# A change to a kernel

A Trainium2 kernel in raw Bass. Each change is traced through the code before it is run; then its result is given, and at the end why.

## The inputs

From the reference program:

~~~python
kernel_name = 'mk_pixart_seq_d4_seqx_r8_2205f4'
~~~

The reference program's inputs, by name, type and shape:

~~~text
x: float32 [32, 128, 128]
cond_1024: float32 [32, 128]
ctx_1024: float32 [32, 77, 128]
mask_BxS2_bf1: bool [32, 77]
mask_SxS_bk0: bool [128, 128]
L0_xcond_adaLN_W: float32 [128, 1152]
L0_xcond_adaLN_b: float32 [1152]
L0_xcond_norm1_w: float32 [128]
L0_xcond_qkv_W: float32 [128, 384]
L0_xcond_attn_out_W: float32 [128, 128]
L0_xcond_normc_w: float32 [128]
L0_xcond_cq_W: float32 [128, 128]
L0_xcond_ck_W: float32 [128, 128]
L0_xcond_cv_W: float32 [128, 128]
L0_xcond_co_W: float32 [128, 128]
L0_xcond_norm2_w: float32 [128]
L0_xcond_mlp_W1: float32 [128, 512]
L0_xcond_mlp_b1: float32 [512]
L0_xcond_mlp_W2: float32 [512, 128]
L0_xcond_mlp_b2: float32 [128]
L1_xcond_ln_gamma: float32 [128]
L1_xcond_ln_beta: float32 [128]
L1_xcond_Wq: float32 [128, 128]
L1_xcond_Wk: float32 [128, 128]
L1_xcond_Wv: float32 [128, 128]
L1_xcond_router_W: float32 [384, 3]
L1_xcond_router_b: float32 [3]
L1_xcond_e_w1: float32 [3, 384, 256]
L1_xcond_e_b1: float32 [3, 256]
L1_xcond_e_w2: float32 [3, 256, 128]
L1_xcond_e_b2: float32 [3, 128]
L1_xcond_gate_w1: float32 [384, 128]
L1_xcond_gate_b1: float32 [128]
L1_xcond_gate_w2: float32 [128, 128]
L1_xcond_gate_b2: float32 [128]
L1_xcond_out_w: float32 [128, 128]
L1_xcond_out_b: float32 [128]
L2_xcond_Wq: float32 [128, 128]
L2_xcond_bq: float32 [128]
L2_xcond_Wkv: float32 [128, 256]
L2_xcond_bkv: float32 [256]
L2_xcond_Wp: float32 [128, 128]
L2_xcond_bp: float32 [128]
L2_xcond_Wss_q: float32 [128, 256]
L2_xcond_bss_q: float32 [256]
L2_xcond_Wss_kv: float32 [128, 256]
L2_xcond_bss_kv: float32 [256]
L3_xcond_ln1_g: float32 [128]
L3_xcond_ln1_b: float32 [128]
L3_xcond_aff1_w: float32 [128, 256]
L3_xcond_aff1_b: float32 [256]
L3_xcond_ln2_g: float32 [128]
L3_xcond_ln2_b: float32 [128]
L3_xcond_aff2_w: float32 [128, 256]
L3_xcond_aff2_b: float32 [256]
L3_xcond_sa_qw: float32 [128, 128]
L3_xcond_sa_qb: float32 [128]
L3_xcond_sa_kw: float32 [128, 128]
L3_xcond_sa_kb: float32 [128]
L3_xcond_sa_vw: float32 [128, 128]
L3_xcond_sa_vb: float32 [128]
L3_xcond_sa_ow: float32 [128, 128]
L3_xcond_sa_ob: float32 [128]
L3_xcond_ca_qw: float32 [128, 128]
L3_xcond_ca_qb: float32 [128]
L3_xcond_ca_kw: float32 [128, 128]
L3_xcond_ca_kb: float32 [128]
L3_xcond_ca_vw: float32 [128, 128]
L3_xcond_ca_vb: float32 [128]
L3_xcond_ca_ow: float32 [128, 128]
L3_xcond_ca_ob: float32 [128]
L3_xcond_ffn_w1: float32 [128, 512]
L3_xcond_ffn_b1: float32 [512]
L3_xcond_ffn_w2: float32 [512, 128]
L3_xcond_ffn_b2: float32 [128]
~~~

## The kernel

This version passes the check below. Parts that the changes do not touch are left out, as marked.

~~~python
from contextlib import ExitStack
import numpy as np
import concourse.bass as bass
from concourse import mybir
F32 = mybir.dt.float32
F32R = mybir.dt.float32r
BF16 = mybir.dt.bfloat16
U8 = mybir.dt.uint8
U32 = mybir.dt.uint32
ALU = mybir.AluOpType
ACT = mybir.ActivationFunctionType
AX_X = mybir.AxisListType.X
B, S, D = 32, 128, 128
NH, HD = 16, 8
NG, NJ, TILE = 4, 4, 32
SK = 77
NE, RH, DFF = 3, 256, 512
EPS = 1e-5
HEAD_SCALE = float(HD) ** -0.5
L1_SCALE = float(D) ** -0.5
MASKED = -(2.0 ** 96)
QUAD = 4
# ... lines 23 to 49 left out
PHASES = [(0, 2 * NB), (2 * NB, NQ)]
# ... lines 51 to 53 left out
        self.engine, self.met = engine, {}
    def wait_ge(self, sem, value):
        if value > self.met.get(id(sem), 0):
            self.engine.wait_ge(sem, value)
            self.met[id(sem)] = value
# ... lines 59 to 61 left out
        self.rope = name == "l0"
        self.gated = name in ("l0", "l0c")
        self.wq, self.wk, self.wv, self.wo = (f"{name}_{s}" for s in "qkvo")
LAYERS = [Layer("l0", 0, S, "qk"), Layer("l0c", NB, SK, "kv"),
          Layer("l2", 2 * NB, SK, None), Layer("l3s", 3 * NB, S, None), Layer("l3c", 4 * NB, SK, None)]
def layer_of(q):
    return LAYERS[q // NB]
class Norm:
    def __init__(self, index, k, slot, kind, q):
        self.index, self.k, self.slot, self.kind, self.q, self.c = index, k, slot, kind, q, q % NB
        self.family = int(kind in ("l2k", "l0m", "l3f"))
        self.n = SK if kind == "l2k" else S
        self.cols = QUAD * self.n
def norms():
    found = []
    for phase, (lo, hi) in enumerate(PHASES):
# ... lines 78 to 87 left out
    for i, (_, slot, kind, q) in enumerate(found):
        family = int(kind in ("l2k", "l0m", "l3f"))
# ... lines 90 to 98 left out
def slots_of(it):
    n, (lo, hi) = it.index - A_NORMS, (4 * q for q in PHASES[it.q >= 2 * NB])
# ... lines 101 to 103 left out
    if last < lo + 3 or it.slot > hi:
        at = [last] * QUAD
    elif it.family:
        at = [last - 1, last - 1, last, last]
    elif last < 4 * NB:
# ... lines 109 to 115 stand in the diff
    for slot_ in sorted(set(stats_)):
        seqs_ = [s_ for s_ in range(QUAD) if stats_[s_] == slot_]
# ... lines 118 to 126 stand in the diff
FOLDS = ["l2", "l3s", "l3c"]
def gate_uses():
# ... lines 129 to 133 left out
def build(nc, a, out_x):
    with ExitStack() as ctx:
        def sb(name, shape, dt=F32):
            return ctx.enter_context(nc.sbuf_tensor(name, shape, dt))
        def psum(name, shape):
            return ctx.enter_context(nc.psum_tensor(name, shape, F32))
        def sem(name):
            return ctx.enter_context(nc.semaphore(name))
# ... lines 142 to 147 left out
        for group in (EARLY, LATE):
            at = 0
# ... lines 150 to 152 left out
        W = {}
        for p, items in PACKS:
            at = 0
# ... lines 156 to 158 left out
        ident = W["ident"]
        condT = W["condT"]
        rows_bc = sb("rows_bc", [128, len(ROWS), D])
        R = {name: rows_bc[:, k, :] for k, name in enumerate(ROWS)}
        mask_qk = sb("mask_qk", [128, 2 * NG * S // 4], U32)
        mask_kv = sb("mask_kv", [B, SK], U8)
        l0mod = sb("l0mod", [128, 9, B])
        l0A = [sb(f"l0A{i}", [128, B]) for i in range(3)]
        live4, dead4 = sb("live4", [128, NG]), sb("dead4", [128, NG])
        neg_qk, neg_kq = sb("neg_qk", [128, NG, S], BF16), sb("neg_kq", [128, NG, S], BF16)
        ident_bf, ones_bf = sb("ident_bf", [128, 128], BF16), sb("ones_bf", [128, 128], BF16)
        cos_live, sin_live = sb("cos_live", [128, 2, S]), sb("sin_live", [128, 2, S])
        select = sb("select", [128, QUAD, S], BF16)
        mk, lift_b, neg_bk = (sb(name, [B, SK]) for name in ("mk", "lift_b", "neg_bk"))
        live_b, dead_b = sb("live_b", [B, 1]), sb("dead_b", [B, 1])
        neg_bk_bf = sb("neg_bk_bf", [B, SK], BF16)
# ... lines 175 to 181 stand in the diff
        xkn = [shared[:, i * QUAD * SK:(i + 1) * QUAD * SK] for i in range(3)]
        ctx_tok = [shared[:, 3 * QUAD * SK + i * QUAD * D:3 * QUAD * SK + (i + 1) * QUAD * D] for i in range(3)]
# ... lines 184 to 193 left out
        rot = [sb(f"rot{i}", [128, QUAD * S]) for i in range(2)]
# ... lines 195 to 197 left out
        VCOLS = QUAD * NH * TILE
# ... lines 199 to 207 left out
        scores = psum("scores", [128, NG, 512])
        row_scores = psum("row_scores", [128, 2, 512])
        quad_bank, av_bank = psum("quads", [128, 512]), psum("weighed", [128, 512])
        banks = [scores[:, j, :] for j in range(NG)] + [row_scores[:, j, :] for j in range(2)] + [quad_bank[:, :], av_bank[:, :]]
        weighed_cols, max_cols = slice(0, 2 * S), slice(2 * S, 3 * S)
        ld = {key: sem("ld_" + key) for key in ["mask_qk", "mask_kv", "ctx", "neg_row", "rows", "gate_rows"]
              + [p_ for p_, _ in PACKS] + [f"x{c}" for c in range(NB)]
              + [f"g{i}" for i in range(2)] + ["ctx_first"] + [f"ctx_tok{i}" for i in range(3)]}
        pack_of = {name: p_ for p_, items in PACKS for name, _ in items}
# ... lines 217 to 227 stand in the diff
        negmax_turned, max_rounded, max_split, nblk_done = (sem(s) for s in ("negmax_turned", "max_rounded", "max_split", "nblk_done"))
        scores_done, shifted, exp_done, av_done = sem("scores_done"), sem("shifted"), sem("exp_done"), sem("av_done")
        nat_done, rden_done, attn_done = sem("nat_done"), sem("rden_done"), sem("attn_done")
        attnT_done, wo_done, wo_read = sem("attnT_done"), sem("wo_done"), sem("wo_read")
        x_gated, x_summed, x_biased, ffn_biased = sem("x_gated"), sem("x_summed"), sem("x_biased"), sem("ffn_biased")
        mlp_in, mlp_act, mlp_out, mlp_read, mlp_delta, mlp_added = (
            sem("mlp_" + s) for s in ("in", "act", "out", "read", "delta", "added"))
# ... lines 235 to 246 left out
        ffn_in, ffn_act, ffn_out, ffn_x = sem("ffn_in"), sem("ffn_act"), sem("ffn_out"), sem("ffn_x")
        l2mod = {n: sb(n + "_mod", [128, 2, B]) for n in MODS}
        l2A = {n: sb(n + "A", [128, B]) for n in MODS}
        l3B = {n: sb(n + "B", [128, B]) for n in ("l3_1", "l3_2")}
        silu_c = sb("silu_c", [128, B])
        def affine(it):
# ... lines 253 to 259 stand in the diff
            n = {"l3s": "l3_1", "l3f": "l3_2"}[it.kind]
            return l2A[n][:, seqs], l3B[n][:, seqs], mod_done, 2 * len(MODS)
# ... lines 262 to 273 left out
        def by_seq(t):
            return t.rearrange("p (b s) -> p b s", b=QUAD)
        def kv_source(q):
            layer, c = layer_of(q), q % NB
            if layer.name in ("l0c", "l3c"):
                return quad(ctxT, c)
            return xkn[c % 3] if layer.name == "l2" else xn[q % 3]
# ... lines 281 to 311 left out
            return t - 4 * hi - 5 if 0 <= t - 4 * hi - 5 < FOLDING else None
# ... lines 313 to 318 stand in the diff
            return scores[:, 1, :] if it.family else quad_bank[:, :]
        def out_bank(q):
            return scores[:, 1, :] if q + 2 in (2 * NB, 2 * NB + 1, NQ, NQ + 1) else quad_bank[:, :]
# ... lines 322 to 331 left out
        mask_f, mask_rc = p[0][:, 0:8, :], [p[0][:, NG * i:NG * (i + 1), :] for i in range(2)]
        lift_rc = [p[0][:, 8 + NG * i:8 + NG * (i + 1), :] for i in range(2)]
        live32, dead_bc = p[1][0:TILE, 6, :], p[1][:, 7, :]
        gates, gate_rows = p[1][0:B, 0:3, :], p[1][0:B, 3:6, :]
# ... lines 336 to 365 left out
        def tensor_program(e):
            w = Waits(e)
            def spread_live():
                w.wait_ge(ld["const"], 16)
                w.wait_ge(dve_setup, DVE_AT["live32"])
                e.matmul(av_bank[:, 0:S], W["ones"][0:TILE, :], live32, start=True, stop=True).then_inc(pe_setup, 1)
            def modulate(chunks):
# ... lines 373 to 379 stand in the diff
                w.wait_ge(dve_setup, DVE_AT["live_diag"])
                for i in range(3):
                    at = (3 * i + 2) * D
                    e.matmul(av_bank[0:B, i * D:(i + 1) * D], condT, W["l0_ada"][:, at:at + D], start=True, stop=True)
                e.transpose(av_bank[0:SK, 3 * D:3 * D + B], neg_bk[:, :], ident[0:B, 0:B])
                e.matmul(av_bank[:, 3 * D + B:3 * D + 2 * B], W["ones"][0:B, :], live_diag[:, :], start=True,
                         stop=True).then_inc(pe_setup, 1)
            def keep_busy(times, bank):
# ... lines 388 to 398 stand in the diff
                    mm = e.transpose(turned_bank(it)[:, s * it.n:(s + 1) * it.n], xh[it.family][0:it.n, s, :],
                                     ident[0:it.n, 0:it.n])
# ... lines 401 to 412 left out
            def project_q(q, seqs=slice(0, QUAD)):
                layer = layer_of(q)
                at = slice(seqs.start * S, seqs.stop * S)
# ... lines 416 to 418 left out
                if seqs.stop == QUAD:
                    mm.then_inc(proj_q, 1)
            def project_k(q, seqs=slice(0, QUAD)):
                layer = layer_of(q)
                at = slice(seqs.start * layer.nk, seqs.stop * layer.nk)
                if layer.name == "l2":
# ... lines 425 to 435 stand in the diff
                mm.then_inc(proj_v, 1)
            def project_out(q):
# ... lines 438 to 440 left out
                                  W[layer_of(q).wo], start=True, stop=True)
# ... lines 442 to 448 stand in the diff
                        at = slice(TILE * (2 * h + i), TILE * (2 * h + i + 1))
                        for c in range(NG):
                            mm = e.matmul(row_banks(n, h)[TILE * c:TILE * (c + 1), i, :], ident_bf[at, at],
                                          neg_qk[at, c, :].unsqueeze(1).to_broadcast([TILE, NJ, S]), start=opens,
                                          stop=not opens, skip_group_check=True, tile_position=(TILE * (2 * h + i), TILE * c))
                    if not opens:
                        mm.then_inc(rows_done, 1)
            def rows(n, h):
# ... lines 457 to 460 left out
                w.wait_ge(qr_done, q + 1)
# ... lines 462 to 467 stand in the diff
                        e.matmul(row_banks(n, h)[:, i, 0:cols], ones_bf[TILE * g:TILE * g + 1, :],
                                 neg_row[TILE * g:TILE * g + 1, b:b + 1, :].to_broadcast([1, NJ, SK]),
                                 start=True, stop=False, skip_group_check=True, tile_position=(TILE * g, 0))
                for i in range(2):
                    at = slice(TILE * (2 * h + i), TILE * (2 * h + i + 1))
                    mm = e.matmul(row_banks(n, h)[:, i, 0:cols], qr[q % 3][at, s * S:(s + 1) * S], kblk_r[n % 2][at, 0:cols],
                                  start=layer.mask is None or masked_after, stop=not masked_after, skip_group_check=True,
                                  tile_position=(TILE * (2 * h + i), 0))
# ... lines 476 to 488 stand in the diff
                            e.matmul(scores[TILE * c:TILE * (c + 1), g, :], ident_bf[at, at],
                                     neg_kq[at, c, :].unsqueeze(1).to_broadcast([TILE, NJ, S]), start=True, stop=False,
                                     skip_group_check=True, tile_position=(TILE * g, TILE * c))
            def exact(n):
# ... lines 493 to 495 left out
                ready, value = k_ready(q)
                w.wait_ge(ready, value)
                w.wait_ge(qblk_done, n + 1)
                for g in range(NG):
                    at = slice(TILE * g, TILE * (g + 1))
                    mm = e.matmul(scores[0:nk, g, :], k_of[q % 3][at, s * nk:(s + 1) * nk], qblk[n % 2][at, :],
                                  start=layer.mask != "qk", stop=False, skip_group_check=True,
                                  tile_position=(TILE * g, 0))
                mm.then_inc(scores_done, 1)
            def shift(n):
# ... lines 506 to 512 stand in the diff
                                  skip_group_check=True, tile_position=(TILE * g, 0))
                    if g % 2:
                        mm.then_inc(shifted, 1)
            def weigh(n):
# ... lines 517 to 521 left out
                for g in range(NG):
                    i2, i1 = divmod(g, 2)
                    for j in range(NJ):
                        at = q % 2 * VCOLS + (s * NH + g * NJ + j) * TILE + (0 if i1 else 16)
# ... lines 526 to 549 left out
            def attention(phase, first=-16, last=None):
                lo, hi = PHASES[phase]
                end = 4 * hi + TAIL if last is None else 4 * lo + last
                jobs, quads, norm_at = range(4 * lo, 4 * hi), range(lo, hi), NORM_AT[phase]
                def scores_read(t):
                    qi, cl = divmod(t, QUAD)
                    if t in norm_at and norm_at[t].family:
                        w.wait_ge(ln_scaled, norm_at[t].index + 1)
                    if cl == 2 and qi - 2 in quads and qi >= hi:
                        w.wait_ge(wo_read, qi - 1)
                    if cl == 2 and qi + 1 in quads:
# ... lines 561 to 567 stand in the diff
                            w.wait_ge(k_done, qi + 2 - NB + 1)
                    if cl == 1 and qi + 3 in quads and layer_of(qi + 3).name == "l3c":
                        w.wait_ge(raw_done, (qi + 3) % NB + 1)
                    if t in norm_at and not norm_at[t].family:
                        w.wait_ge(ln_scaled, norm_at[t].index + 1)
# ... lines 573 to 590 left out
                def quad_work(t, qi, cl):
                    early = max(min(2 * t + 1, 8 * hi), 8 * lo)
                    if cl == 2 and qi + 1 in quads:
                        w.wait_ge(exp_done, early)
                        project_v(qi + 1)
# ... lines 596 to 605 stand in the diff
                    if t in norm_at and not norm_at[t].family:
                        turn_normed(norm_at[t])
# ... lines 608 to 612 left out
                for t in range(4 * lo + first, end):
# ... lines 614 to 625 left out
                    if t in jobs:
                        exact(t)
# ... lines 628 to 635 stand in the diff
                        mask_rows(t + 6, 0, False)
                        if cl == 3 and qi + 1 in quads:
# ... lines 638 to 642 left out
                    else:
                        if t - 1 in jobs:
# ... lines 645 to 653 stand in the diff
                    if masked and cl == 2 and qi + 1 in quads:
# ... lines 655 to 664 stand in the diff
                        second_layer(phase, second_layer_at(t, hi), hi)
                    if phase == 0 and folding_at(t, hi) is not None:
                        fold_weights(folding_at(t, hi))
            def first_prototypes(slot):
# ... lines 669 to 685 left out
            def hidden_layer(c, k):
                n = HIDDEN * c + k
                bank = hidden_banks[n % 3]
                w.wait_ge(h_z, n - 2)
                w.wait_ge(r_evT, c + 1)
                for part, src in ((0, nx[c % 2]), (1, evT[c % 2][:, :])):
                    at = part * NE * RH + (k - 1) * 128
# ... lines 693 to 695 left out
            def expert_mix(c, s):
                n = QUAD * c + s
                bank = (last_mix_banks if c == NB - 1 else mix_banks)[n % 2]
# ... lines 699 to 869 left out
        def vector_program(e):
            w = Waits(e)
            def take_stats(it, seqs):
# ... lines 873 to 877 left out
                w.wait_ge(ln_bn[f], QUAD * it.k + seqs[-1] + 1)
                w.wait_ge(ln_xhat, BEFORE2[it.index] + 1)
                for s in seqs:
# ... lines 881 to 887 stand in the diff
                e.tensor_reduce(live4[:, :], mask_rc[0], AX_X, ALU.max).then_inc(dve_setup, 1)
                w.wait_ge(dve_setup, DVE_AT["live4"])
                e.tensor_tensor(live32.rearrange("p (c s) -> p c s", c=NG), ident[0:TILE, 0:TILE].unsqueeze(1).to_broadcast([TILE, NG, TILE]),
                                live4[0:TILE, :].unsqueeze(2).to_broadcast([TILE, NG, TILE]), ALU.mult).then_inc(dve_setup, 1)
            def setup_rope():
# ... lines 893 to 909 stand in the diff
                e.tensor_tensor(lift_rc[0], mask_rc[0], dead4[:, :].unsqueeze(2).to_broadcast([128, NG, S]),
                                ALU.max).then_inc(dve_setup, 1)
                w.wait_ge(dve_setup, DVE_AT["lift_rows"])
                e.tensor_scalar(neg_qk[:, :, :], lift_rc[0], -1.0, -MASKED, ALU.add, ALU.mult).then_inc(dve_setup, 1)
# ... lines 914 to 924 stand in the diff
                w.wait_ge(dve_setup, DVE_AT["mk"])
                e.tensor_reduce(live_b[:, :], mk[:, :], AX_X, ALU.max).then_inc(dve_setup, 1)
                w.wait_ge(dve_setup, DVE_AT["live_b"])
                e.tensor_scalar(dead_b[:, :], live_b[:, :], -1.0, 1.0, ALU.mult, ALU.add).then_inc(dve_setup, 1)
                w.wait_ge(dve_setup, DVE_AT["dead_b"])
                e.tensor_scalar(lift_b[:, :], mk[:, :], dead_b[:, 0:1], -1.0, ALU.max, ALU.add).then_inc(dve_setup, 1)
                w.wait_ge(dve_setup, DVE_AT["lift_b"])
                e.tensor_scalar(neg_bk[:, :], lift_b[:, :], -MASKED, None, ALU.mult).then_inc(dve_setup, 1)
                w.wait_ge(dve_setup, DVE_AT["neg_bk"])
                e.tensor_copy(neg_bk_bf[:, :], neg_bk[:, :]).then_inc(dve_setup, 1)
                e.tensor_scalar(live_diag[:, :], ident[0:B, 0:B], live_b[:, 0:1], None, ALU.mult).then_inc(dve_setup, 1)
            def setup_gates():
                w.wait_ge(pe_setup, PE_AT["kv"])
                w.wait_ge(ld["gate_rows"], 16)
                e.tensor_tensor(gates, av_bank[0:B, 0:3 * D].rearrange("p (g d) -> p g d", g=3), gate_rows,
                                ALU.add).then_inc(dve_setup, 1)
# ... lines 941 to 946 stand in the diff
                scale, _, ready, value = affine(it)
                w.wait_ge(ready, value)
                w.wait_ge(ln_turned, it.index + 1)
                w.wait_ge(ln_done, it.index)
                e.tensor_tensor(by_seq(hat[:, 0:it.cols]), by_seq(turned_bank(it)[:, 0:it.cols]),
                                scale.unsqueeze(2).to_broadcast([128, QUAD, it.n]), ALU.mult).then_inc(ln_scaled, 1)
            def rotate(q, which):
# ... lines 954 to 966 stand in the diff
                w.wait_ge(qblk_done, 4 * (q - 3) + 4)
                w.wait_ge(qr_done, q - 2)
                e.tensor_scalar(q_of[q % 3], quad_bank[:, :], W[layer.name + "_qb"], None, ALU.add).then_inc(q_done, 1)
# ... lines 970 to 1046 left out
                    e.tensor_scalar(b2_in[:, k, :], W["ones"], W["l1_b2"][:, k:k + 1], None, ALU.mult)
# ... lines 1048 to 1108 left out
            def attention(phase, first=-16, last=None):
# ... lines 1110 to 1124 left out
                for t in range(4 * lo + first, end):
# ... lines 1126 to 1165 left out
                    if cl == 3 and qi + 3 in quads and not layer_of(qi + 3).rope and not q_by_act(qi + 3):
                        take_q(qi + 3)
# ... lines 1168 to 1184 stand in the diff
                            softmax_divide(0)
                        if t == 4 * hi + 17:
# ... lines 1187 to 1305 left out
                        e.tensor_scalar(vb_rows[k], W["ones"], W[n + "_vb"], None, ALU.mult).then_inc(bias_in, 1)
# ... lines 1307 to 1317 left out
            attention(1, -4)
# ... lines 1319 to 1324 stand in the diff
                w.wait_ge(ln_rstd[f], it.k)
                w.wait_ge(pool_setup, 1)
                e.activation(logv[f][0:it.n, :], mv[f][i][0:it.n, :, 1], ACT.Ln, bias=eps_col[0:it.n, 0:1]).then_inc(ln_log[f], 1)
                w.wait_ge(ln_log[f], it.k + 1)
                w.wait_ge(ln_xhat, BEFORE2[it.index] + 1)
                e.activation(rst[f][i][0:it.n, :], logv[f][0:it.n, :], ACT.Exp, scale=-0.5).then_inc(ln_rstd[f], 1)
# ... lines 1331 to 1337 left out
            def round_q(q):
                ready, value = q_ready(q)
# ... lines 1340 to 1342 left out
            def take_k(q):
# ... lines 1344 to 1348 left out
                if layer.mask == "kv":
                    done = e.copy(k_of[q % 3][:, 0:cols], quad_bank[:, 0:cols])
                else:
                    done = e.activation(k_of[q % 3][:, 0:cols], quad_bank[:, 0:cols], ACT.Identity,
                                        bias=W[layer.name + "_kb"])
# ... lines 1354 to 1424 left out
            def attention(phase, first=-16, last=None):
                lo, hi = PHASES[phase]
                end = 4 * hi + TAIL if last is None else 4 * lo + last
                jobs, quads, norm_at = range(4 * lo, 4 * hi), range(lo, hi), NORM_AT[phase]
                for t in range(4 * lo + first, end):
# ... lines 1430 to 1444 left out
                    if cl == 1 and qi + 3 in quads and layer_of(qi + 3).name == "l3c":
# ... lines 1446 to 1451 stand in the diff
                        take_q(qi + 3)
                    if phase == 0 and last is None:
# ... lines 1454 to 1456 left out
            def mlp_hidden(phase, c, hi):
                func, bias, in_done, out_done, act_done = (
                    (ACT.Gelu_apprx_tanh, "l0_b1", mlp_in, mlp_out, mlp_act), (ACT.Gelu, "l3_b1", ffn_in, ffn_out, ffn_act))[phase]
                w.wait_ge(scores_done, 4 * hi)
                for f in range(4):
# ... lines 1462 to 1467 stand in the diff
                w.wait_ge(h_z, HIDDEN * c + k + 1)
                e.activation(hidden[c % 2][k], hidden[c % 2][k], ACT.Silu).then_inc(h_done, 1)
            def gate_sigmoid(c):
                w.wait_ge(g_z, c + 1)
                w.wait_ge(d_added, c - 1)
                e.activation(gate_sig[c % 2], gate_z, ACT.Tanh, scale=0.5).then_inc(g_tanh, 1)
# ... lines 1474 to 1515 left out
        def pool_program(e):
            w = Waits(e)
            def prepare_values():
                e.memset(v[:, :], 0.0).then_inc(pool_zeroed, 1)
            def place_ones(times):
                w.wait_ge(pool_zeroed, times)
# ... lines 1522 to 1527 stand in the diff
            w.wait_ge(ld["const"], 16)
            def spread_q(n):
                q, s = divmod(n, QUAD)
                ready, value = q_ready(q)
                w.wait_ge(ready, value)
# ... lines 1533 to 1536 left out
            def spread_k(n):
                q, s = divmod(n, QUAD)
                nk = layer_of(q).nk
                ready, value = k_ready(q)
                w.wait_ge(ready, value)
                w.wait_ge(rows_done, 2 * n - 2)
                e.tensor_tensor(kblk_r[n % 2][:, 0:NJ * nk].rearrange("p (j k) -> p j k", j=NJ),
                                k_of[q % 3][:, s * nk:(s + 1) * nk].unsqueeze(1).to_broadcast([128, NJ, nk]),
                                W["own_head"].unsqueeze(2).to_broadcast([128, NJ, nk]), ALU.mult).then_inc(kblk_r_done, 1)
            def add_rotated(q, which):
                dst = (q_of, k_of)[which][q % 3]
# ... lines 1548 to 1554 stand in the diff
                w.wait_ge(ln_rstd[f], it.k + 1)
                w.wait_ge(ln_turned, BEFORE[it.index] + 1)
# ... lines 1557 to 1559 left out
                w.wait_ge(ln_centred, it.index + 1)
                e.tensor_tensor(hat_x, hat_x, rst[f][i][0:it.n, :].unsqueeze(2).to_broadcast([it.n, QUAD, D]),
                                ALU.mult).then_inc(ln_xhat, 1)
            def shift_normed(it):
                _, shift, ready, value = affine(it)
# ... lines 1565 to 1586 left out
            def add_out(q):
# ... lines 1588 to 1590 left out
                e.tensor_tensor(xs, xs, gated[q % 2][:, :], ALU.add).then_inc(x_summed, 1)
            def attention(phase, first=-16, last=None):
                lo, hi = PHASES[phase]
                end = 4 * hi + TAIL if last is None else 4 * lo + last
                jobs, quads, norm_at = range(4 * lo, 4 * hi), range(lo, hi), NORM_AT[phase]
                for t in range(4 * lo + first, end):
# ... lines 1597 to 1605 stand in the diff
                    if t - 2 in jobs:
                        normalise(t - 2)
# ... lines 1608 to 1730 left out
    ident = np.eye(128, dtype=np.float32)
# ... lines 1732 to 1741 left out
    slot_rows = (row % 16 // NJ == np.arange(QUAD)).astype(np.float32)
# ... lines 1743 to 1758 left out
    wq, wk, wv = (z("L0", "qkv_W")[:, c * D:(c + 1) * D] for c in range(3))
# ... lines 1760 to 1763 left out
    for layer, n, names in (("L0", "l0", ("mlp_W1", "mlp_b1", "mlp_W2", "mlp_b2")),
                            ("L3", "l3", ("ffn_w1", "ffn_b1", "ffn_w2", "ffn_b2"))):
# ... lines 1766 to 1814 left out
~~~

## The check

Each version is built for the chip and then run in the instruction-level simulator with its race detector on. The run must end, and the outputs must be finite and agree with the reference within bounds. A version can fail by a data race, a semaphore race, a deadlock, NaN or inf, wrong values, a read of memory that it has not written, or a refusal by the build. The simulator fills memory that was never written with NaN and refuses most reads of bytes that still belong to an earlier tile. The race detector takes semaphore waits and drains, with what follows from them, as order. Queue order serves between TensorE's matmuls and transposes, except in the row-tile case below; on another engine it does not order a compute instruction's write after an earlier compute instruction's read, whatever the distance. It also counts as data races, when nothing orders them, two engines on one PSUM bank and 32-partition quadrant, reads included; two matmuls from different row tiles of one tiling mode into one bank and quadrant; and two Pool instructions in which different Q7 cores both read or both write the same 16 partitions, the cores being counted from each operand's start partition. A wait on an engine's compute instruction covers its earlier compute instructions. Most reads of SBUF or PSUM bytes last written under another tensor's name are refused, padding included.

## Change 1, to the kernel above

~~~diff
--- before.py
+++ after.py
@@ -109,7 +109,7 @@
         at = [last - 1, last - 1, last, last]
     else:
         at = [last - 2, last - 1, last, last] if it.kind == "l2" else [last - 2, last, last, last]
-    return at, it.slot - (1 if it.family else 2), it.slot - 1
+    return at, it.slot - (1 if it.family else 2), it.slot - (2 if it.index == 1 else 1)
 STATS_AT, ROOT_AT, XHAT_AT = ({} for _ in range(3))
 for it_ in NORMS:
     stats_, root_, xhat_ = slots_of(it_)
@@ -118,9 +118,11 @@
         STATS_AT.setdefault((it_.q >= 2 * NB, slot_), []).append((it_, seqs_))
     ROOT_AT.setdefault((it_.q >= 2 * NB, root_), []).append(it_)
     XHAT_AT.setdefault((it_.q >= 2 * NB, xhat_), []).append(it_)
-DVE_SETUP = ["ident_bf", "mask_f", "live4", "live32", "cos0", "cos1", "sin0", "sin1", "dead_bc", "l0mod0", "l0A0",
-             "dead4", "lift_rows", "neg_qk", "mk", "live_b", "dead_b", "lift_b", "neg_bk", "neg_bk_bf", "live_diag",
-             "l0mod1", "l0A1", "l0A2", "select", "ones_bf", "lift_cols", "neg_kq", "gates", "neg_kb", "live_bc", "l0A1_live", "l0mod_live"]
+DVE_SETUP = ["mask_f", "live4", "live32", "cos0", "sin0", "dead_bc", "l0mod0", "l0A0",
+             "mk", "live_b", "dead_b", "lift_b", "neg_bk", "neg_bk_bf", "live_diag", "dead4", "lift_rows", "neg_qk",
+             "gates", "neg_kb", "live_bc", "l0A1_live", "l0mod_live", "lift_cols"]
+ACT_SETUP = ["cos1", "sin1", "ident_bf", "select", "ones_bf", "l0mod1", "l0A1", "l0A2", "neg_kq"]
+ACT_AT = {name: k + 1 for k, name in enumerate(ACT_SETUP)}
 DVE_AT = {name: k + 1 for k, name in enumerate(DVE_SETUP)}
 PE_AT = {"live": 1, "ada0": 2, "ada1": 3, "kv": 4}
 MODS = ["l2q", "l2k", "l3_1", "l3_2"]
@@ -175,7 +177,7 @@
         neg_kb = sb("neg_kb", [SK, B])
         live_diag = sb("live_diag", [B, B])
         live_bc = sb("live_bc", [128, B])
-        eps_col, half_col = sb("eps_col", [128, 1]), sb("half_col", [128, 1])
+        eps_col, half_col, masked_col = (sb(name, [128, 1]) for name in ("eps_col", "half_col", "masked_col"))
         shared = sb("shared", [128, 3 * QUAD * SK + 3 * QUAD * D])
         neg_row = shared[:, 0:B * SK // 2].bitcast(BF16).rearrange("p (b k) -> p b k", b=B)
         g_bc = [shared[:, B * SK // 2 + i * QUAD * D:B * SK // 2 + (i + 1) * QUAD * D] for i in range(2)]
@@ -217,11 +219,11 @@
         stored, gates_stored = sem("stored"), sem("gates_stored")
         def L(name):
             return ld[pack_of[name]]
-        dve_setup, pe_setup, pool_setup, pool_zeroed = sem("dve_setup"), sem("pe_setup"), sem("pool_setup"), sem("pool_zeroed")
+        dve_setup, pe_setup, act_setup, pool_setup, pool_zeroed = (sem(s) for s in ("dve_setup", "pe_setup", "act_setup", "pool_setup", "pool_zeroed"))
         ln_bn, ln_stats, ln_log, ln_rstd = ([sem(f"{s}{f}") for f in range(2)] for s in ("ln_bn", "ln_stats", "ln_log", "ln_rstd"))
         ln_centred, ln_xhat, ln_turned, ln_scaled, ln_done = sem("ln_centred"), sem("ln_xhat"), sem("ln_turned"), sem("ln_scaled"), sem("ln_done")
         raw_turned, raw_done = sem("raw_turned"), sem("raw_done")
-        proj_q, proj_k, proj_v, rope_turned = sem("proj_q"), sem("proj_k"), sem("proj_v"), sem("rope_turned")
+        proj_q, proj_k, proj_v, rope_first, rope_turned = (sem(s) for s in ("proj_q", "proj_k", "proj_v", "rope_first", "rope_turned"))
         rope_half, rope_done, q_done, k_done = sem("rope_half"), sem("rope_done"), sem("q_done"), sem("k_done")
         qr_done, v_done, qblk_done, kblk_r_done = sem("qr_done"), sem("v_done"), sem("qblk_done"), sem("kblk_r_done")
         rows_in, rows_done, max_done = sem("rows_in"), sem("rows_done"), sem("max_done")
@@ -253,7 +255,8 @@
             seqs = slice(it.c * QUAD, (it.c + 1) * QUAD)
             if it.kind in ("l0", "l0c", "l0m"):
                 i = ("l0", "l0c", "l0m").index(it.kind)
-                return l0A[i][:, seqs], l0mod[:, 3 * i, seqs], dve_setup, DVE_AT["l0mod_live" if i == 1 else f"l0A{i}"]
+                ready, value = ((dve_setup, DVE_AT["l0A0"]), (dve_setup, DVE_AT["l0mod_live"]), (act_setup, ACT_AT["l0A2"]))[i]
+                return l0A[i][:, seqs], l0mod[:, 3 * i, seqs], ready, value
             if it.kind in ("l2k", "l2"):
                 n = {"l2k": "l2k", "l2": "l2q"}[it.kind]
                 return l2A[n][:, seqs], l2mod[n][:, 1, seqs], mod_done, 2 * len(MODS)
@@ -313,6 +316,12 @@
         def second_layer_at(t, hi):
             c, rest = divmod(t - 4 * hi - 3, 2)
             return c if rest == 0 and 0 <= c < NB else None
+        def k_bank(q):
+            return quad_bank[:, :] if q else scores[:, 1, :]
+        def rope_by_pool(q, which):
+            return layer_of(q).rope and (q, which) != (0, 1)
+        def mod_bank(c):
+            return row_scores[:, 1, :] if c < 2 else scores[:, 0, :]
         def q_ready(q):
             return (rope_done, 2 * q + 1) if layer_of(q).rope else (q_done, q - NB + 1)
         def turned_bank(it):
@@ -373,7 +382,7 @@
                 w.wait_ge(ld["w_ada"], 16)
                 w.wait_ge(ld["cond"], 16)
                 for c in chunks:
-                    mm = e.matmul(row_scores[:, 1, c * B:(c + 1) * B], W["l0_ada"][:, c * 128:(c + 1) * 128], condT,
+                    mm = e.matmul(mod_bank(c)[:, c * B:(c + 1) * B], W["l0_ada"][:, c * 128:(c + 1) * 128], condT,
                                   start=True, stop=True)
                 mm.then_inc(pe_setup, 1)
             def gates_and_context():
@@ -388,11 +397,10 @@
                 for _ in range(times):
                     e.matmul(bank, ident, W["ones"], start=True, stop=True)
             w.wait_ge(ld["const"], 16)
-            keep_busy(7, scores[:, 2, 0:128])
+            keep_busy(4, scores[:, 2, 0:128])
             spread_live()
             keep_busy(3, scores[:, 2, 0:128])
             modulate(range(2))
-            keep_busy(3, scores[:, 2, 0:128])
             def turn_normed(it):
                 w.wait_ge(ln_xhat, it.index + 1)
                 for s in range(QUAD):
@@ -425,11 +433,12 @@
                     w.wait_ge(ln_done, NORM_OF["l2k", q].index + 1)
                 elif layer.name in ("l0c", "l3c"):
                     w.wait_ge(ld["ctx"], 16)
-                mm = e.matmul(quad_bank[:, at], W[layer.wk], kv_source(q)[:, at], start=True, stop=True)
+                mm = e.matmul(k_bank(q)[:, at], W[layer.wk], kv_source(q)[:, at], start=True, stop=True)
                 if seqs.stop == QUAD:
                     mm.then_inc(proj_k, 1)
             def project_v(q):
                 layer = layer_of(q)
+                w.wait_ge(act_setup, ACT_AT["l0mod1"])
                 for s in range(QUAD):
                     mm = e.matmul(scores[0:layer.nk, 0, s * D:(s + 1) * D],
                                   kv_source(q)[:, s * layer.nk:(s + 1) * layer.nk], W[layer.wv], start=True, stop=True)
@@ -442,7 +451,8 @@
                 mm.then_inc(wo_done, 1)
             def mask_rows(n, h, opens):
                 if layer_of(n // QUAD).mask == "qk":
-                    w.wait_ge(dve_setup, DVE_AT["l0mod1"])
+                    w.wait_ge(dve_setup, DVE_AT["neg_qk"])
+                    w.wait_ge(act_setup, ACT_AT["ident_bf"])
                     if opens:
                         w.wait_ge(*row_banks_read(n, h))
                     for i in range(2):
@@ -462,6 +472,7 @@
                 w.wait_ge(*row_banks_read(n, h))
                 if layer.mask == "kv":
                     w.wait_ge(ld["neg_row"], 64)
+                    w.wait_ge(act_setup, ACT_AT["ones_bf"])
                     b = n % B
                     for i in range(2):
                         g = 2 * h + i
@@ -476,13 +487,13 @@
                 mm.then_inc(rows_in if masked_after else rows_done, 1)
             def turn_max(q):
                 w.wait_ge(max_split, q + 1)
-                w.wait_ge(dve_setup, DVE_AT["ident_bf"])
+                w.wait_ge(act_setup, ACT_AT["ident_bf"])
                 e.matmul(av_bank[:, max_cols], max_parts[:, :, :, :].rearrange("p g h c -> p (g h c)"), ident_bf[:, :],
                          start=True, stop=True).then_inc(negmax_turned, 1)
             def mask_scores(n):
                 if layer_of(n // QUAD).mask == "qk":
                     w.wait_ge(exp_done, 2 * n)
-                    w.wait_ge(dve_setup, DVE_AT["neg_kq"])
+                    w.wait_ge(act_setup, ACT_AT["neg_kq"])
                     for c in range(NG):
                         for g in range(NG):
                             at = slice(TILE * g, TILE * (g + 1))
@@ -506,7 +517,7 @@
                 q, s = divmod(n, QUAD)
                 nk = layer_of(q).nk
                 w.wait_ge(nblk_done, q + 1)
-                w.wait_ge(dve_setup, DVE_AT["select"])
+                w.wait_ge(act_setup, ACT_AT["select"])
                 for g in range(NG):
                     at = slice(TILE * g, TILE * (g + 1))
                     mm = e.matmul(scores[0:nk, g, :], select[at, s, 0:nk], nblk[q % 2][at, :], start=False, stop=True,
@@ -561,7 +572,7 @@
                         w.wait_ge(v_done, qi + 2)
                 def quads_read(t):
                     qi, cl = divmod(t, QUAD)
-                    if cl == 0 and qi + 2 in quads:
+                    if cl == 0 and qi + 2 in quads and qi + 2 != 0:
                         if layer_of(qi + 2).rope:
                             w.wait_ge(rope_half, 4 * (qi + 2) + 4)
                         else:
@@ -596,10 +607,12 @@
                     if t in norm_at and norm_at[t].family:
                         w.wait_ge(exp_done, early)
                         turn_normed(norm_at[t])
+                    if t == -2 * QUAD:
+                        project_k(0)
                     for back in range(1, QUAD + 1):
                         quads_read(t - back)
                     rest = slice(2 if is_wide(t) else 0, QUAD)
-                    if cl == 0 and qi + 2 in quads:
+                    if cl == 0 and qi + 2 in quads and t != -2 * QUAD:
                         project_k(qi + 2, rest)
                     if cl == 1 and qi + 3 in quads and layer_of(qi + 3).name == "l3c":
                         turn_x(qi + 3)
@@ -628,8 +641,6 @@
                         shift(t)
                     if is_wide(t):
                         quad_ahead(qi, cl)
-                    if t == 4 * lo - 7 and phase == 0:
-                        keep_busy(5, scores[:, 2, 0:128])
                     if t + 6 in jobs:
                         rows(t + 6, 0)
                     if masked:
@@ -645,9 +656,8 @@
                             weigh(t - 1)
                         if t + 6 in jobs:
                             mask_rows(t + 6, 0, False)
-                        if phase == 0 and -6 <= t < 0:
-                            w.wait_ge(dve_setup, len(DVE_SETUP) if t > -3 else DVE_AT["dead_bc"])
-                            keep_busy(3, av_bank[:, 0:128])
+                        if t in (-6, -4, -3):
+                            keep_busy(3, scores[:, 0, 0:128])
                         if cl == 3 and qi + 1 in quads:
                             turn_max(qi + 1)
                         quad_work(t, qi, cl)
@@ -655,10 +665,13 @@
                         turn_max(qi + 1)
                     if phase == 0 and last is None:
                         first_prototypes(t - 4 * hi)
-                    if t == -10:
+                    if t == -11:
                         modulate(range(2, 9))
-                    if t == -3:
+                    if t == -8:
                         gates_and_context()
+                    if t == -7:
+                        w.wait_ge(act_setup, ACT_AT["l0mod1"])
+                        keep_busy(5, scores[:, 0, 0:128])
                     if first_layer_at(t, hi) is not None:
                         first_layer(phase, first_layer_at(t, hi), hi)
                     if second_layer_at(t, hi) is not None:
@@ -881,7 +894,6 @@
                     e.bn_aggr(mv[f][it.k % 2][0:it.n, s, :], bn[f][0:it.n, s, :]).then_inc(ln_stats[f], 1)
             def setup_masks():
                 w.wait_ge(ld["const"], 16)
-                e.tensor_copy(ident_bf[:, :], ident).then_inc(dve_setup, 1)
                 w.wait_ge(ld["mask_qk"], 16)
                 e.tensor_copy(mask_f.rearrange("p c s -> p (c s)"), mask_qk[:, :].bitcast(U8)).then_inc(dve_setup, 1)
                 w.wait_ge(dve_setup, DVE_AT["mask_f"])
@@ -893,17 +905,13 @@
                 w.wait_ge(pe_setup, PE_AT["live"])
                 for table, src in ((cos_live, W["rope_cos"]), (sin_live, W["rope_sin"])):
                     e.tensor_tensor(table[:, 0, :], av_bank[:, 0:S], src, ALU.mult).then_inc(dve_setup, 1)
-                    e.tensor_copy(table[:, 1, :], src).then_inc(dve_setup, 1)
                 e.tensor_scalar(dead_bc, av_bank[:, 0:S], -1.0, 1.0, ALU.mult, ALU.add).then_inc(dve_setup, 1)
-            def setup_modulation(part):
-                chunks = slice(2, 9) if part else slice(0, 2)
-                n = chunks.stop - chunks.start
-                w.wait_ge(pe_setup, PE_AT[f"ada{part}"])
-                e.tensor_tensor(l0mod[:, chunks, :], row_scores[:, 1, chunks.start * B:chunks.stop * B].rearrange("p (c b) -> p c b", c=n),
-                                W["l0_ada_b"][:, chunks].unsqueeze(2).to_broadcast([128, n, B]), ALU.add).then_inc(dve_setup, 1)
-                w.wait_ge(dve_setup, DVE_AT[f"l0mod{part}"])
-                for i, name in ((1, "l0_normc"), (2, "l0_norm2")) if part else ((0, "l0_norm1"),):
-                    e.tensor_scalar(l0A[i][:, :], l0mod[:, 3 * i + 1, :], 1.0, W[name], ALU.add, ALU.mult).then_inc(dve_setup, 1)
+            def setup_modulation():
+                w.wait_ge(pe_setup, PE_AT["ada0"])
+                e.tensor_tensor(l0mod[:, 0:2, :], mod_bank(0)[:, 0:2 * B].rearrange("p (c b) -> p c b", c=2),
+                                W["l0_ada_b"][:, 0:2].unsqueeze(2).to_broadcast([128, 2, B]), ALU.add).then_inc(dve_setup, 1)
+                w.wait_ge(dve_setup, DVE_AT["l0mod0"])
+                e.tensor_scalar(l0A[0][:, :], l0mod[:, 1, :], 1.0, W["l0_norm1"], ALU.add, ALU.mult).then_inc(dve_setup, 1)
             def setup_row_mask():
                 e.tensor_scalar(dead4[:, :], live4[:, :], -1.0, 1.0, ALU.mult, ALU.add).then_inc(dve_setup, 1)
                 w.wait_ge(dve_setup, DVE_AT["dead4"])
@@ -914,11 +922,6 @@
             def setup_column_mask():
                 w.wait_ge(dve_setup, DVE_AT["dead_bc"])
                 e.tensor_tensor(lift_rc[1], mask_rc[1], dead_bc.unsqueeze(1).to_broadcast([128, NG, S]), ALU.max).then_inc(dve_setup, 1)
-                w.wait_ge(dve_setup, DVE_AT["lift_cols"])
-                e.tensor_scalar(neg_kq[:, :, :], lift_rc[1], -1.0, -MASKED, ALU.add, ALU.mult).then_inc(dve_setup, 1)
-            def setup_constants():
-                e.tensor_copy(select[:, :, :], W["slot_rows"].unsqueeze(2).to_broadcast([128, QUAD, S])).then_inc(dve_setup, 1)
-                e.tensor_copy(ones_bf[:, :], W["ones"]).then_inc(dve_setup, 1)
             def setup_context_mask():
                 w.wait_ge(ld["mask_kv"], 16)
                 e.tensor_copy(mk[:, :], mask_kv[:, :]).then_inc(dve_setup, 1)
@@ -941,6 +944,7 @@
                 e.tensor_copy(neg_kb[:, :], av_bank[0:SK, 3 * D:3 * D + B]).then_inc(dve_setup, 1)
                 e.tensor_copy(live_bc[:, :], av_bank[:, 3 * D + B:3 * D + 2 * B]).then_inc(dve_setup, 1)
                 w.wait_ge(dve_setup, DVE_AT["live_bc"])
+                w.wait_ge(act_setup, ACT_AT["l0A2"])
                 for t in (l0A[1][:, :], l0mod[:, 3, :]):
                     e.tensor_tensor(t, t, live_bc[:, :], ALU.mult).then_inc(dve_setup, 1)
             def scale_normed(it):
@@ -954,13 +958,22 @@
                 live = 0 if which == 0 else 1
                 dst = (q_of, k_of)[which][q % 3]
                 proj, freed = ((proj_q, (qblk_done, 4 * (q - 3) + 4)), (proj_k, (scores_done, 4 * (q - 3) + 4)))[which]
-                w.wait_ge(dve_setup, DVE_AT["sin1"])
+                bank = k_bank(q) if which else quad_bank[:, :]
+                w.wait_ge(dve_setup, DVE_AT["sin0"])
+                w.wait_ge(act_setup, ACT_AT["sin1"])
                 w.wait_ge(proj, q + 1)
                 w.wait_ge(*freed)
-                e.tensor_tensor(by_seq(dst), by_seq(quad_bank[:, :]),
+                e.tensor_tensor(by_seq(dst), by_seq(bank),
                                 cos_live[:, live:live + 1, :].to_broadcast([128, QUAD, S]), ALU.mult).then_inc(rope_half, 1)
                 w.wait_ge(rope_done, 2 * (q - 1) + which + 1)
-                e.stream_shuffle(rot[which][:, :], quad_bank[:, :], [i ^ (HD // 2) for i in range(TILE)]).then_inc(rope_half, 1)
+                e.stream_shuffle(rot[which][:, :], bank, [i ^ (HD // 2) for i in range(TILE)]).then_inc(rope_half, 1)
+                if not rope_by_pool(q, which):
+                    w.wait_ge(rope_half, 4 * q + 2 * which + 2)
+                    e.tensor_tensor(by_seq(rot[which][:, :]), by_seq(rot[which][:, :]),
+                                    sin_live[:, live:live + 1, :].to_broadcast([128, QUAD, S]), ALU.mult).then_inc(rope_first, 1)
+                    w.wait_ge(rope_first, 1)
+                    w.wait_ge(rope_done, 2 * q + which)
+                    e.tensor_tensor(dst, dst, rot[which][:, :], ALU.add).then_inc(rope_done, 1)
             def take_q(q):
                 layer = layer_of(q)
                 w.wait_ge(proj_q, q + 1)
@@ -1168,17 +1181,14 @@
                     if t == -13:
                         setup_rope()
                     if t == -12:
-                        setup_modulation(0)
+                        setup_modulation()
+                        setup_context_mask()
                     if t == -10:
                         setup_row_mask()
-                        setup_context_mask()
-                    if t == -8:
-                        setup_modulation(1)
-                        setup_constants()
+                    if t == -7:
+                        setup_gates()
                     if t == -4:
                         setup_column_mask()
-                    if t == -3:
-                        setup_gates()
                     if phase == 0 and last is None:
                         if t == 4 * hi + 13:
                             softmax_max(0)
@@ -1319,6 +1329,24 @@
         def scalar_program(e):
             w = Waits(e)
             e.preload_act_table_set("natural_log_exp_and_others")
+            def setup_constants():
+                w.wait_ge(ld["const"], 16)
+                e.copy(cos_live[:, 1, :], W["rope_cos"]).then_inc(act_setup, 1)
+                e.copy(sin_live[:, 1, :], W["rope_sin"]).then_inc(act_setup, 1)
+                e.copy(ident_bf[:, :], ident).then_inc(act_setup, 1)
+                e.copy(select[:, :, :], W["slot_rows"].unsqueeze(2).to_broadcast([128, QUAD, S])).then_inc(act_setup, 1)
+                e.copy(ones_bf[:, :], W["ones"]).then_inc(act_setup, 1)
+            def setup_modulation():
+                w.wait_ge(pe_setup, PE_AT["ada1"])
+                for c in range(2, 9):
+                    done = e.activation(l0mod[:, c, :], mod_bank(c)[:, c * B:(c + 1) * B], ACT.Identity, bias=W["l0_ada_b"][:, c:c + 1])
+                done.then_inc(act_setup, 1)
+                w.wait_ge(act_setup, ACT_AT["l0mod1"])
+                for i, name in ((1, "l0_normc"), (2, "l0_norm2")):
+                    e.activation(l0A[i][:, :], l0mod[:, 3 * i + 1, :], ACT.Identity, bias=W[name], scale=W[name]).then_inc(act_setup, 1)
+            def setup_column_mask():
+                w.wait_ge(dve_setup, DVE_AT["lift_cols"])
+                e.activation(neg_kq[:, :, :], lift_rc[1], ACT.Identity, bias=masked_col[:, 0:1], scale=-MASKED).then_inc(act_setup, 1)
             def root(it):
                 f, i = it.family, it.k % 2
                 w.wait_ge(ln_stats[f], QUAD * it.k + QUAD)
@@ -1446,6 +1474,10 @@
                         take_x(qi + 3)
                     if cl == 1 and qi + 2 in quads:
                         round_q(qi + 2)
+                    if t == -9:
+                        setup_modulation()
+                    if t == -4:
+                        setup_column_mask()
                     if phase == 0 and t == 4 * hi + 10:
                         routed_root(0)
                     if cl == 3 and qi + 3 in quads and q_by_act(qi + 3):
@@ -1462,6 +1494,7 @@
                     w.wait_ge(in_done, 4 * c + f + 1)
                     w.wait_ge(out_done, c - 1)
                     e.activation(mlp_h[c % 2][f], mlp_banks[f], func, bias=W[bias][:, f:f + 1]).then_inc(act_done, 1)
+            setup_constants()
             attention(0)
             e.activation(silu_c[:, :], condT, ACT.Silu).then_inc(silu_c_done, 1)
             def hidden_silu(c, k):
@@ -1522,6 +1555,7 @@
                 e.memset(v[:, 16:16 + 2 * VCOLS].rearrange("p (h c) -> p h c", c=TILE)[:, :, HD:HD + 1],
                          1.0).then_inc(pool_setup, 1)
             e.memset(half_col[:, :], 0.5)
+            e.memset(masked_col[:, :], MASKED)
             e.memset(eps_col[:, :], EPS).then_inc(pool_setup, 1)
             prepare_values()
             place_ones(1)
@@ -1548,7 +1582,7 @@
                 w.wait_ge(rope_half, 4 * q + 2 * which + 2)
                 e.tensor_tensor(by_seq(rot[which][:, :]), by_seq(rot[which][:, :]),
                                 sin_live[:, which:which + 1, :].to_broadcast([128, QUAD, S]), ALU.mult).then_inc(rope_turned, 1)
-                w.wait_ge(rope_turned, 2 * q + which + 1)
+                w.wait_ge(rope_turned, 2 * q + which + 1 - (q > 0))
                 e.tensor_tensor(dst, dst, rot[which][:, :], ALU.add).then_inc(rope_done, 1)
             def normalise_x(it):
                 f, i = it.family, it.k % 2
@@ -1597,9 +1631,9 @@
                     qi, cl = divmod(t, QUAD)
                     if t + 1 in jobs:
                         spread_q(t + 1)
-                    if cl == 0 and qi + 2 in quads and layer_of(qi + 2).rope:
+                    if cl == 0 and qi + 2 in quads and rope_by_pool(qi + 2, 0):
                         add_rotated(qi + 2, 0)
-                    if cl == 1 and qi + 2 in quads and layer_of(qi + 2).rope:
+                    if cl == 1 and qi + 2 in quads and rope_by_pool(qi + 2, 1):
                         add_rotated(qi + 2, 1)
                     if t + 7 in jobs:
                         spread_k(t + 7)
~~~

### Trace

1. Hunks in order.
- `slots_of`: norm index 1 gets xhat slot `it.slot - 2`.
- `DVE_SETUP` is reordered to 24 names. `ACT_SETUP` has 9, on new semaphore `act_setup`.
- New `masked_col` [128,1]; new semaphores `act_setup`, `rope_first`.
- `affine`: `l0A2` is now waited on `act_setup`.
- `k_bank(0)` is `scores[:, 1]`; `mod_bank(c>=2)` is `scores[:, 0]`; `rope_by_pool` excludes (0,1).
- TensorE: `keep_busy` calls move and the `len(DVE_SETUP)` wait goes. `project_k(0)` moves ahead of `quads_read` at t=-8, modulate goes to t=-11, gates to t=-8.
- VectorE: setup pieces leave or move; `rotate(0,1)` finishes its own rope.
- ScalarE: `setup_constants`, `setup_modulation`, `setup_column_mask`.
- Pool: `masked_col` memset, a `rope_turned` count, a skipped `add_rotated(0,1)`.

2. Do the DVE numbers match issue order? Masks: mask_f 1, live4 2, live32 3. Rope: cos0 4, sin0 5, dead_bc 6. t=-12: l0mod0 7, l0A0 8, then mk 9, live_b, dead_b, lift_b, neg_bk, neg_bk_bf, live_diag 15. t=-10: dead4, lift_rows, neg_qk 18. t=-7: gates 19, neg_kb 20, live_bc 21, l0A1_live 22, l0mod_live 23. t=-4: lift_cols 24. All 24 agree.

3. ACT numbers: cos1 1, sin1 2, ident_bf 3, select 4, ones_bf 5. At t=-9 `done.then_inc` on the last of seven activations gives 6, then l0A1 7, l0A2 8. At t=-4 neg_kq gives 9. These agree. `pe_setup`: live 1, ada0 2, ada1 (t=-11) 3, kv (t=-8) 4, also in order.

4. Are the ScalarE values equal? The Trainium skill's ScalarE page gives `func(scale * in + bias)` as one fused multiply-add. l0A: `x*w + w` equals `(x+1)*w` up to rounding. neg_kq: lift 0 gives -2^96; lift 1 gives 2^96 - 2^96 = 0, the old values. Bias and scale as [128,1] operands are legal, and ScalarE reads PSUM.

5. Is `masked_col` written before its read at t=-4? The Pool memset precedes the `eps_col` memset that increments `pool_setup`. ScalarE `root` has `w.wait_ge(pool_setup, 1)` for the first norms, which must run before q=0 is projected, so before t=-4. That wait covers the earlier memset.

6. Inputs of `setup_constants`: only `ld["const"]` is waited. `rope_cos` was read on VectorE with no pack but const waited for, so it fits. `slot_rows` was formerly read after later waits, and its pack stands in left-out lines; nothing printed contradicts const. `l0_ada_b` and the norm weights keep the same upstream wait, `pe_setup`.

7. Bank `scores[:, 0]`: PE writes chunks 2..8 at t=-11 (columns 64 to 287) and ScalarE reads at t=-9. The next printed PE write is `keep_busy` at t=-7, behind `act_setup` 6. t=-6, -4, -3 follow. `project_v(0)` is at t=-2, also behind 6. No reader of the bank falls between.

8. Bank `scores[:, 1]`: `project_k(0)` writes it at t=-8 and VectorE reads it twice in `rotate(0,1)`. Which PE write comes next? `mask_scores(0)` writes all four g banks after `act_setup` 9. That needs lift_cols, issued on VectorE at t=-4 after `rotate(0,1)`, so both reads are covered. Family norms that use this bank are of kinds l2k, l0m, l3f, not in the opening. The skipped `quads_read` at qi+2=0 guarded quad_bank for k, which k no longer occupies; the q read is still guarded by the cl=3 entry.

9. `row_scores[:, 1]` still holds chunks 0 and 1, read at t=-12. PE writes it next in mask_rows(0,1) at t=-5, behind rows(0,0) at t=-6, which needs `qr_done`, hence `rope_done`, hence VectorE's later rotate. The bank is free by then.

10. `av_bank`: the removed `len(DVE_SETUP)` wait guarded PE against the gates reads. What guards them now? cos0, sin0, dead_bc read columns 0:S; gates_and_context waits `live_diag` 15 > 6. After the gates reads (t=-7), the printed `keep_busy` on `av_bank` is gone. The first remaining writer is `turn_max(0)` near t=-2, behind `max_split` 1. That depends on rows maxima, which VectorE appears to take after rows(0,0) at t=-6, later than `setup_gates`. weigh(0) follows mask_scores(0), behind 24.

11. Aliases in `p[0]`, `p[1]`: ScalarE reads `lift_rc[1]` at t=-4 and exp(0) later writes `p[0]` on the same engine. Queue order does not serve there. PE waits neg_kq 9 in `mask_scores(0)` and the exp consumes those scores, so the chain closes it. The dead_bc read ends before lift_cols 24, also inside that chain. The gates store's wait is left out.

12. In-place l0A1 and l0mod[:,3] on VectorE: `w.wait_ge(act_setup, ACT_AT["l0A2"])` (8) covers both ScalarE writes, and ScalarE's l0A activations read rows 4 and 7, not 3.

13. Rope counts. Pool (0,0): waits `rope_half` 2, `rope_turned` 1, sets `rope_done` 1. VectorE (0,1): `rope_half` 4, `rope_first` 1, `rope_done` 1, then sets 2. Pool (1,0): `rope_half` 6, `rope_turned` 2+0+1-1 = 2, true as the second increment; sets `rope_done` 3. Can it overtake VectorE's increment? `rope_half` 6 comes from a later VectorE instruction, so no. Pool (1,1): `rope_turned` 3. rotate(1,1) waits `rope_done` 2 before reusing rot[1]. For q=15 the value is 2*15+1+1-1 = 31 for 31 Pool turns. The sin_live read on Pool follows VectorE's waits on sin0 and sin1.

14. Can the new cross waits close a cycle? VectorE (0,1) waits for Pool (0,0), whose printed place is t=-8. Pool's xhat of norm 1 now comes a slot earlier and waits for `ln_rstd`, hence stats of norm 1. If Pool put that xhat before (0,0) while VectorE put the stats after (0,1), a hang would follow. Root is at slot-2 too and stats are no later, but the slot numbers and call order are left out, so the cycle is not shown. VectorE t=-7 waits ScalarE t=-9, which waits PE t=-11; PE t=-8 waits VectorE t=-12; PE t=-7 waits ScalarE t=-9. All point backwards.

15. ScalarE t=-4 waits VectorE t=-4, whose lift_cols itself waits only for dead_bc, behind row-max and rope work in VectorE's queue. PE needs neg_kq only at job 0.

16. Weighing: no certain fault appears. What is left is a hang around norm 1 and the pack of `slot_rows`, both resting on unseen lines. The riskiest new access is k of quad 0 in `scores[:, 1]`, closed by `w.wait_ge(act_setup, ACT_AT["neg_kq"])`. The forecast is a pass.

Verdict before the run: it passes the check (chance of passing: 77 in 100).

### Result

The version passed the check. It also gave the right result on a Trainium2 chip.

## Why change 1 passed

A near version failed with a semaphore race:

~~~text
SemaphoreRace: DVE (I-9159) increments semaphore 153:rope_turned from 1 to 2 and is not ordered after Pool (I-15070)'s wait for it >= 1, which can be met by Pool (I-15068) (incremented it to 1) and also by this update: on hardware the wait may pass after either.
~~~

From that version to this one:

~~~diff
--- before.py
+++ after.py
@@ -224,5 +224,5 @@
         ln_centred, ln_xhat, ln_turned, ln_scaled, ln_done = sem("ln_centred"), sem("ln_xhat"), sem("ln_turned"), sem("ln_scaled"), sem("ln_done")
         raw_turned, raw_done = sem("raw_turned"), sem("raw_done")
-        proj_q, proj_k, proj_v, rope_turned = sem("proj_q"), sem("proj_k"), sem("proj_v"), sem("rope_turned")
+        proj_q, proj_k, proj_v, rope_first, rope_turned = (sem(s) for s in ("proj_q", "proj_k", "proj_v", "rope_first", "rope_turned"))
         rope_half, rope_done, q_done, k_done = sem("rope_half"), sem("rope_done"), sem("q_done"), sem("k_done")
         qr_done, v_done, qblk_done, kblk_r_done = sem("qr_done"), sem("v_done"), sem("qblk_done"), sem("kblk_r_done")
@@ -971,6 +971,6 @@
                     w.wait_ge(rope_half, 4 * q + 2 * which + 2)
                     e.tensor_tensor(by_seq(rot[which][:, :]), by_seq(rot[which][:, :]),
-                                    sin_live[:, live:live + 1, :].to_broadcast([128, QUAD, S]), ALU.mult).then_inc(rope_turned, 1)
-                    w.wait_ge(rope_turned, 2 * q + which + 1)
+                                    sin_live[:, live:live + 1, :].to_broadcast([128, QUAD, S]), ALU.mult).then_inc(rope_first, 1)
+                    w.wait_ge(rope_first, 1)
                     w.wait_ge(rope_done, 2 * q + which)
                     e.tensor_tensor(dst, dst, rot[which][:, :], ALU.add).then_inc(rope_done, 1)
@@ -1583,5 +1583,5 @@
                 e.tensor_tensor(by_seq(rot[which][:, :]), by_seq(rot[which][:, :]),
                                 sin_live[:, which:which + 1, :].to_broadcast([128, QUAD, S]), ALU.mult).then_inc(rope_turned, 1)
-                w.wait_ge(rope_turned, 2 * q + which + 1)
+                w.wait_ge(rope_turned, 2 * q + which + 1 - (q > 0))
                 e.tensor_tensor(dst, dst, rot[which][:, :], ALU.add).then_inc(rope_done, 1)
             def normalise_x(it):
~~~

The place most easily broken is the rope of quad 0, now split between two engines. Pool multiplies `rot[0]`, raises `rope_turned`, waits for 1 and adds. VectorE does the same work for `rot[1]`.

In the near version VectorE also raised `rope_turned`. The message names that increment, "from 1 to 2", against Pool's wait for 1. Nothing ordered VectorE's multiply after Pool's, so either increment could meet Pool's wait. On hardware the add could then have read `rot[0]` before Pool's own multiply had finished.

Here VectorE signals on `rope_first`, so every `rope_turned` increment is Pool's, in `add_rotated`. Pool makes one turn fewer, which `2 * q + which + 1 - (q > 0)` takes into account: (0,0) waits for 1, (1,0) for 2, (1,1) for 3.

`rope_done` is still shared, but VectorE runs `w.wait_ge(rope_done, 2 * q + which)` first, so its increment from 1 to 2 comes after Pool's. The deciding rule, that a wait must not be meetable by different unordered increments, comes from the message and the stated check.

The trace in hindsight. The forecast was right. Step 13 decided it: the counts and the `rope_done` order hold. It did not say why VectorE needs its own semaphore, which is the risk that the near version shows.

Step 13 is false in "For q=15 the value is 2*15+1+1-1 = 31 for 31 Pool turns". Only layer `l0` has rope. With `B` 32 and `QUAD` 4 it has 8 quads, so the last is q=7, with value 15 for 15 Pool turns.

Step 8's "cl=3 entry" and its place for `rotate(0,1)`, step 6's pack for `slot_rows`, step 10's "appears to take" and step 14's order for norm 1 rested on left-out lines. The pass settles these doubts for the check, and the chip run gave the right result.

To carry over. When one step of a shared sequence moves to another engine, check every semaphore that both engines now increment: unless an earlier wait orders the moved increment, no wait may be meetable by different unordered increments; here a semaphore of its own, with the remaining waits recounted, saw to that.
